# A change to a kernel

A Trainium2 kernel in raw Bass. Each change is traced through the code before it is run; then its result is given, and at the end why.

## The inputs

From the reference program:

~~~python
kernel_name = 'mk_decoder_preln_d1_seqx_r8_83f4bb'
~~~

The reference program's inputs, by name, type and shape:

~~~text
x: float32 [64, 64, 128]
ctx_768: float32 [64, 64, 96]
L0_attn_key: float32 [4, 256, 128]
L0_attn_value: float32 [4, 256, 128]
L0_attn_in_proj_weight: float32 [384, 128]
L0_attn_out_proj_weight: float32 [128, 128]
L0_xattn_Wq: float32 [128, 128]
L0_xattn_bq: float32 [128]
L0_xattn_Wk: float32 [96, 128]
L0_xattn_bk: float32 [128]
L0_xattn_Wv: float32 [96, 128]
L0_xattn_bv: float32 [128]
L0_xattn_W1: float32 [128, 256]
L0_xattn_b1: float32 [256]
L0_xattn_W2: float32 [256, 128]
L0_xattn_b2: float32 [128]
L0_ffn_wq: float32 [128, 128]
L0_ffn_wk: float32 [128, 128]
L0_ffn_wv: float32 [128, 128]
L0_ffn_wo: float32 [128, 128]
L0_ffn_w_router: float32 [128, 8]
L0_ffn_wg: float32 [8, 128, 384]
L0_ffn_wu: float32 [8, 128, 384]
L0_ffn_wd: float32 [8, 384, 128]
L0_ffn_g1: float32 [128]
L0_ffn_g2: float32 [128]
~~~

## The kernel

This version passes the check below. Parts that the changes do not touch are left out, as marked.

~~~python
from contextlib import ExitStack
import numpy as np
import concourse.bass as bass
from concourse import mybir
F32 = mybir.dt.float32
BF16 = mybir.dt.bfloat16
I32 = mybir.dt.int32
ALU = mybir.AluOpType
ACT = mybir.ActivationFunctionType
AX = mybir.AxisListType
P = 128
BATCH, SEQ, E, CE = 64, 64, 128, 96
HEADS, D = 16, 8
TOKENS = BATCH * SEQ
TILE, SUB = 512, 4
TILES = TOKENS // TILE
SUBS = TOKENS // P
EXPERTS, HIDDEN = 8, 384
HC = HIDDEN // P
FF = 256
W_GATE, W_UP, W_DOWN = 0, HIDDEN, 2 * HIDDEN
# ... lines 22 to 33 stand in the diff
SLOTS = 4
GROUPS = HEADS // SLOTS
ROWS = P // GROUPS
# ... lines 37 to 49 stand in the diff
def by_slot(w):
# ... lines 51 to 53 left out
def constants():
# ... lines 55 to 68 left out
    c[:, C_SIN:C_SIN + SEQ] = np.tile(np.repeat(np.sin(emb).T, SLOTS, axis=0), (GROUPS, 1))
    q, k = np.arange(P)[:, None] % SEQ, np.arange(SEQ)[None, :]
# ... lines 71 to 79 stand in the diff
JOBS = sorted(((t, k) for t in range(TILES) for k in range(KINDS)), key=lambda x: 3 * x[0] + 10 * x[1])
N_JOBS = len(JOBS)
TILE_OF, KIND_OF = [t for t, _ in JOBS], [k for _, k in JOBS]
JOB_OF = {x: n for n, x in enumerate(JOBS)}
DISTANCE = 4
assert all(JOB_OF[t, k + 1] - JOB_OF[t, k] >= DISTANCE for t in range(TILES) for k in range(KINDS - 1))
STEPS = {
# ... lines 87 to 92 left out
    -1: {SELF: (((), ()), (("oT",), ("wo",)), ((), ()), ((), ())),
         CROSS: (((), ()), (("oT",), ("h0",)), (("h1",), ()), (("ff",), ())),
# ... lines 95 to 105 stand in the diff
def first_steps():
    for name in ("st", "ap", "xT", "k", "q", "v"):
        yield name, 0
# ... lines 109 to 117 stand in the diff
            following = (n, p + 1) if p < SUB - 1 else (n + 1, 0)
            if following[0] < N_JOBS:
# ... lines 120 to 132 left out
        self.c, self.bank = c, c % BANKS
    def filled(self):
        return self.c + 1
    def drained(self):
        return self.c // BANKS + 1
# ... lines 138 to 153 left out
USES, NORMS = count_uses()
# ... lines 155 to 159 left out
def wait(eng, sem, value):
    if value > 0:
        eng.wait_ge(sem, value)
# ... lines 163 to 165 left out
def _build(nc, ctx, a, out):
    def sb(name, shape, dt=F32):
        return ctx.enter_context(nc.sbuf_tensor(name, shape, dt))
    def sem(name):
        return ctx.enter_context(nc.semaphore(name))
    const = sb("const", [P, C_ALL])
    ident = const[:, C_ID:C_ID + P]
# ... lines 173 to 189 left out
    small = sb("small", [P, 16])
# ... lines 191 to 199 stand in the diff
    rboth = [sb(f"rboth{r}", [P, SUB]) for r in range(2)]
# ... lines 201 to 204 left out
    oT = sb("oT", [P, TILE])
    h1T = sb("h1T", [P, 2, TILE])
    hT = sb("hT", [P, TILE])
    qT = [sb(f"qT{r}", [P, TILE]) for r in range(2)]
    kS = [sb(f"kS{r}", [P, TILE]) for r in range(2)]
    room = [sb(f"room{r}", [P, HEADS * TILE]) for r in range(2)]
    xs = [room[0][:, HALF * TILE + t * TILE:HALF * TILE + (t + 1) * TILE].rearrange("p (s e) -> p s e", s=SUB)
# ... lines 212 to 216 left out
    probsT = [sb(f"probsT{r}", [P, HEADS // 2, P]) for r in range(2)]
# ... lines 218 to 266 stand in the diff
    ps_o, ps_g = ring[0:2]
# ... lines 268 to 272 left out
    pool_const = sem("pool_const")
# ... lines 274 to 285 left out
    ring_filled = sem("ring_filled")
    ring_drained = [sem(f"ring_drained{r}") for r in range(BANKS)]
# ... lines 288 to 291 left out
    normed = sem("normed")
    third_rows = sem("third_rows")
    b2_added = sem("b2_added")
# ... lines 295 to 313 stand in the diff
    xbT_filled, xbT_copied = sem("xbT_filled"), sem("xbT_copied")
    gu_filled, tanh_ready, gated, h_ready = sem("gu_filled"), sem("tanh_ready"), sem("gated"), sem("h_ready")
# ... lines 316 to 430 stand in the diff
    def later(eng, sem_, value):
        if value > 0:
            eng.wait_ge(sem_, value)
    def there(i, c):
        return 0 <= i * UNROLL + c < USED
    g_bank = [banks[:, r, 0:HIDDEN] for r in range(2)]
    u_bank = [banks[:, 2 + r, 0:HIDDEN] for r in range(2)]
# ... lines 438 to 446 stand in the diff
            sl = slice(t * SUBS // PARTS, (t + 1) * SUBS // PARTS)
            for k in range(2):
                y_k = y_dram[k * TOKENS:(k + 1) * TOKENS].rearrange("(p s) e -> p s e", p=P)
                sp.dma_start(y_both[k][:, sl, :], y_k[:, sl, :]).then_inc(y_loaded[t], 16)
        for t in range(TILES):
# ... lines 452 to 494 stand in the diff
        pe.wait_ge(experts_loaded, 16 * (2 + HC))
        def expert(i, c):
            j = i * UNROLL + c
            at = expert_at[0:1, j:j + 1]
# ... lines 499 to 502 left out
        def rows_T(i, c):
# ... lines 504 to 510 stand in the diff
            pe.wait_ge(w_copied, j + 1)
# ... lines 512 to 530 left out
        def step(i, c):
            e = expert(i, c)
            if there(i, c + 3):
                rows_T(i, c + 3)
            if there(i, c + 2):
                gate_up(i, c + 2)
            down(i, c, e)
        blocks(step)
    def experts_act(act):
# ... lines 540 to 547 left out
        def rows_out(i, c):
# ... lines 549 to 551 left out
            nc.scalar.activation(xbT[c % 2], x_bank, ACT.Copy).then_inc(xbT_copied, 1)
        def tanh(i, c):
            j, r = i * UNROLL + c, c % 2
            act.wait_ge(gu_filled, j + 1)
# ... lines 556 to 562 stand in the diff
# ... lines 563 to 567 left out
        def step(i, c):
            if there(i, c + 3):
                rows_out(i, c + 3)
                hold_weights(i, c + 3)
            if there(i, c + 2):
                tanh(i, c + 2)
        blocks(step)
    def experts_dve(dve):
        V = nc.vector
        def gate(i, c):
# ... lines 578 to 582 left out
            V.tensor_tensor(hh[r], th[r], u_bank[r], ALU.mult).then_inc(h_ready, 1)
        def copy_y(i, c):
# ... lines 585 to 591 stand in the diff
            if there(i, c + 2):
# ... lines 593 to 618 stand in the diff
    c_t = a["ctx_768"].rearrange("b q e -> (b q) e").rearrange("(t s p) e -> t p s e", s=SUB, p=P)
    out_t = out.rearrange("b q e -> (b q) e").rearrange("(t s p) e -> t p s e", s=SUB, p=P)
    def column(name, lo=0):
        return a[name][lo:lo + P].rearrange("(p o) -> p o", o=1)
# ... lines 623 to 625 left out
    def _(sp):
# ... lines 627 to 632 left out
        first = [(w_given[:, 0:3, :], a["L0_attn_in_proj_weight"].rearrange("(k p) e -> p k e", p=P)),
                 (const[:], a["const"]), (w_given[:, 3, :], a["L0_attn_out_proj_weight"])]
        assert len(first) == N_FIRST_LOADS
        load_x(0)
        for dst, src in first:
# ... lines 638 to 651 left out
        for dst, src in loads:
            sp.dma_start(dst, src).then_inc(weights_loaded, 16)
        def spread_keys(n):
# ... lines 655 to 659 left out
            if KIND_OF[n] == ROTARY:
                sp.wait_ge(k_rotated, TILE_OF[n] + 1)
            else:
                u = used("k", n)
# ... lines 664 to 675 stand in the diff
            sp.dma_start(w_exp[:, :, W_UP:W_DOWN], a["L0_ffn_wu"].rearrange("x p h -> p x h"))\
# ... lines 677 to 689 left out
        for n in range(N_JOBS):
            if n + 2 < N_JOBS:
# ... lines 692 to 702 stand in the diff
        mm = nc.tensor.matmul
# ... lines 704 to 723 left out
        def transposes(ps_g, src, rows=P):
            for s in range(SUB):
                last = nc.tensor.transpose(ps_g[0:rows, s * P:(s + 1) * P], src[:, s, :], ident)
            return last
# ... lines 728 to 734 left out
        def drained(u):
            pe.wait_ge(ring_drained[u.bank], u.drained())
        def free(u):
            wait(pe, ring_drained[u.bank], u.drained() - 1)
        def use(name, n):
# ... lines 740 to 752 left out
            elif name in ("wo", "h0", "h1"):
                drained(used("oT", n))
            elif name == "ff":
                drained(used("h0", n))
# ... lines 757 to 762 stand in the diff
            if name == "xT":
                last = transposes(ps_g, xh)
            elif name == "cT":
                last = transposes(ps_g, cin[t % 2], CE)
# ... lines 767 to 773 stand in the diff
                    last = mm(ps_g[:, s * P:(s + 1) * P], oT[:, s * P:(s + 1) * P], w, start=True, stop=True)
# ... lines 775 to 782 left out
# ... lines 783 to 788 stand in the diff
                last = values(ps_g, src, w)
# ... lines 790 to 850 left out
# ... lines 851 to 862 stand in the diff
        def exps(n, p):
            pair = n * SUB + p
            if pair >= 2:
                act.wait_ge(ring_filled, used("att", *divmod(pair - 2, SUB)).filled())
# ... lines 867 to 888 left out
# ... lines 889 to 897 stand in the diff
            v = vbd[n % 2][:].rearrange("p (k c) -> p k c", c=2 * (D + 1))
            ps = ring[u.bank][:].rearrange("p (k c) -> p k c", c=D)
            for q in range(2):
                rows = slice(SEQ * q, SEQ * q + SEQ)
                last = nc.scalar.activation(v[rows, :, q * (D + 1):q * (D + 1) + D], ps[rows], ACT.Copy)
            last.then_inc(ring_drained[u.bank], 1)
        def use(name, n):
            kind, r = KIND_OF[n], n % 2
            if name == "ap":
                apply(n)
            elif name == "ap2":
# ... lines 909 to 915 stand in the diff
                values_out(u, n)
                return
            if name == "k":
                wait(act, kbd_loaded[r], 16 * SLOTS * (n // 2))
            act.wait_ge(ring_filled, u.filled())
            ps_g = ring[u.bank]
# ... lines 922 to 947 left out
        first = first_steps()
# ... lines 949 to 963 left out
        nc.scalar.activation(w_turned[:], turned, ACT.Copy).then_inc(setup_drained, 1)
        act.wait_ge(setup_filled, 3)
        nc.scalar.activation(w_f[:, 3:5, :], turned, ACT.Copy).then_inc(setup_drained, 1)
        walk(steps, nothing, nothing, nothing, exps)
# ... lines 968 to 978 stand in the diff
        def shift_scores(n, p):
            pair = n * SUB + p
            dve.wait_ge(scores_ready, pair + 1)
            V.reduce_max(rmax[p % 2][:].rearrange("p (g k) -> p g k", g=GROUPS), ps_s, AX.X).then_inc(rmax_ready, 1)
# ... lines 983 to 1012 left out
        def use(name, n):
            kind, t = KIND_OF[n], TILE_OF[n]
            if name == "st":
                if kind == SELF:
                    dve.wait_ge(x_loaded[t], 16)
                else:
                    u = used("wo" if kind == CROSS else "ff", JOB_OF[t, kind - 1])
                    dve.wait_ge(ring_drained[u.bank], u.drained())
                stats_of(NORMS["st", n], xs[t])
            elif name == "st2":
# ... lines 1023 to 1029 stand in the diff
                elif name == "wo" and kind == ROTARY:
                    wait(dve, base_ready, t)
# ... lines 1032 to 1037 left out
                ps_g = ring[u.bank]
                drained = ring_drained[u.bank]
                by_sub = ps_g[:].rearrange("p (s e) -> p s e", s=SUB)
                if name == "ff" or name == "wo" and kind == SELF:
# ... lines 1042 to 1050 stand in the diff
                     .then_inc(drained, 1)
# ... lines 1052 to 1056 left out
        first = first_steps()
        for name, n in first:
            use(name, n)
            if name == "ap":
# ... lines 1061 to 1068 stand in the diff
        V.tensor_copy(in_slots(w_xqk[0:CE, 1, :]), by_slot(w_x[0:CE, 1, :]))
        V.tensor_copy(in_slots(ident_slots[:]), by_slot(ident))
        for k in range(2):
            V.tensor_scalar(in_slots(w_f[:, k, :]), by_slot(w_given_f[:, k, :]), cols[:, 5:6], None, ALU.mult)
# ... lines 1073 to 1082 stand in the diff
    def _(pool):
        G = nc.gpsimd
# ... lines 1085 to 1091 left out
        def step(out_, x, y, op, last=None):
            wait(pool, pool_step, count[0])
            ins = G.tensor_tensor(out_, x, y, op)
            ins.then_inc(pool_step, 1)
            count[0] = count[0] + 1
            if last is not None:
                pool.wait_ge(pool_step, count[0])
                pool.sem_inc(last, 1)
# ... lines 1100 to 1127 left out
        def use(name, n):
# ... lines 1129 to 1133 left out
            elif name == "ap" and kind == CROSS:
                pool.wait_ge(normed, NORMS["st", n])
# ... lines 1136 to 1143 stand in the diff
                if name == "kr":
                    wait(pool, kbd_loaded[r], 16 * SLOTS * (n // 2))
                    G.tensor_tensor(kS[r][:], rope[:, 2, :], rope[:, 3, :], ALU.add).then_inc(k_rotated, 1)
# ... lines 1147 to 1151 left out
        first = first_steps()
# ... lines 1153 to 1160 left out
        for r in range(2):
            v = vbd[r][:].rearrange("p (k c) -> p k c", c=2 * (D + 1))
            for q in range(2):
                rows = slice(SEQ * q, SEQ * q + SEQ)
                last = G.memset(v[rows, :, q * (D + 1) + D:q * (D + 1) + D + 1], 1.0)
        last.then_inc(pool_const, 1)
        pool.wait_ge(pool_const, 1)
        G.memset(kbd[0][:, SLOTS // 2:, :], 0.0).then_inc(keys_cleared[0], 1)
# ... lines 1169 to 1176 stand in the diff
          "L0_xattn_W1", "L0_xattn_b1", "L0_xattn_W2", "L0_xattn_b2",
# ... lines 1178 to 1193 left out
~~~

## The check

Each version is built for the chip and then run in the instruction-level simulator with its race detector on. The run must end, and the outputs must be finite and agree with the reference within bounds. A version can fail by a data race, a semaphore race, a deadlock, NaN or inf, wrong values, a read of memory that it has not written, or a refusal by the build. The simulator fills memory that was never written with NaN and refuses most reads of bytes that still belong to an earlier tile. The race detector takes semaphore waits and drains, with what follows from them, as order. Queue order serves between TensorE's matmuls and transposes, except in the row-tile case below; on another engine it does not order a compute instruction's write after an earlier compute instruction's read, whatever the distance. It also counts as data races, when nothing orders them, two engines on one PSUM bank and 32-partition quadrant, reads included; two matmuls from different row tiles of one tiling mode into one bank and quadrant; and two Pool instructions in which different Q7 cores both read or both write the same 16 partitions, the cores being counted from each operand's start partition. A wait on an engine's compute instruction covers its earlier compute instructions. Most reads of SBUF or PSUM bytes last written under another tensor's name are refused, padding included.

## Change 1, to the kernel above

~~~diff
--- before.py
+++ after.py
@@ -22,12 +22,11 @@
 W_ALL = W_DOWN + HC * E
 USED = (2 * TOKENS + EXPERTS * (P - 1)) // P
 BLOCKS = USED + 1
-CHOICES = 2 * SUBS
-CHUNK = 16
 UNROLL = 8
+DUMMIES = USED - 2 * TOKENS // P
+REGION = TOKENS // P + 1
+ROW = E + 2
 HELD = 4
-TURNS = BLOCKS // UNROLL
-assert BLOCKS == TURNS * UNROLL
 SCALE = float(D) ** -0.5
 VW = HEADS * (D + 1)
 HALF = HEADS // 2
@@ -37,13 +36,11 @@
 QUARTER = P // 4
 BANKS = 4
 C_ID, C_ROT, C_LOW, C_COS, C_SIN, C_MASK, C_IOTA, C_BLK = 0, 128, 256, 384, 448, 512, 576, 584
-C_COL = C_BLK + BLOCKS
-C_SPARE = C_COL + 1
-C_WIDE = C_SPARE + BLOCKS
-C_HEAD = C_WIDE + P
-C_ALL = C_HEAD
+C_ROW = C_BLK + BLOCKS
+C_PAD = C_ROW + 2 * SUBS
+C_ALL = C_PAD + EXPERTS + DUMMIES
 N_FIRST_LOADS, N_LOADS = 3, 18
-EXPORT = 2 * 16
+MOVED = 2 * SUB * 16
 def slot_row(c):
     h, d = divmod(c, D)
     return h // SLOTS * ROWS + d * SLOTS + h % SLOTS
@@ -71,9 +68,10 @@
     c[:, C_MASK:C_MASK + SEQ] = np.where(k > q, -1e30, 0.0)
     c[:, C_IOTA:C_IOTA + EXPERTS] = np.arange(EXPERTS)
     c[:, C_BLK:C_BLK + BLOCKS] = np.arange(BLOCKS)
-    c[:, C_COL] = np.arange(P)
-    c[:, C_SPARE:C_SPARE + BLOCKS] = 2 * TOKENS + P * np.arange(BLOCKS)[None, :] + np.arange(P)[:, None]
-    c[:, C_WIDE:C_WIDE + P] = np.arange(P)
+    p, sub = np.arange(P)[:, None], np.arange(SUBS)[None, :]
+    for k in range(2):
+        c[:, C_ROW + k * SUBS:C_ROW + (k + 1) * SUBS] = k * TOKENS + p * SUBS + sub
+    c[:, C_PAD:C_PAD + EXPERTS + DUMMIES] = 2 * TOKENS + P * np.arange(EXPERTS + DUMMIES)[None, :] + p
     return c
 SELF, CROSS, ROTARY = range(3)
 KINDS = 3
@@ -95,11 +93,15 @@
          ROTARY: (((), ()), (("oT",), ("wo", "st2")), ((), ("ap2",)), ((), ("hT",)))},
     -2: {SELF: (((), ()), ((), ()), ((), ()), ((), ())),
          CROSS: (((), ()), ((), ()), ((), ()), ((), ())),
-         ROTARY: (((), ("lg",)), ((), ()), ((), ()), ((), ()))},
+         ROTARY: (((), ("lg",)), ((), ("rk",)), ((), ("s0",)), ((), ("s1",)))},
+    -3: {SELF: (((), ()), ((), ()), ((), ()), ((), ())),
+         CROSS: (((), ()), ((), ()), ((), ()), ((), ())),
+         ROTARY: (((), ()), ((), ("s2", "s3")), ((), ()), ((), ()))},
 }
-NOT_ON_PE = ("st", "ap", "ap3", "st2", "ap2")
+MOVES = ("s0", "s1", "s2", "s3")
+NOT_ON_PE = ("st", "ap", "ap3", "st2", "ap2") + MOVES
 def steps_at(n, p, place):
-    for away in (-2, -1, 1, 2):
+    for away in (-3, -2, -1, 1, 2):
         if 0 <= n + away < N_JOBS:
             for name in STEPS[away][KIND_OF[n + away]][p][place]:
                 yield name, n + away
@@ -109,9 +111,19 @@
     for name in ("st", "ap", "xT", "k"):
         yield name, 1
 def last_steps():
-    yield "lg", N_JOBS - 2
-    for name in ("oT", "wo", "st2", "ap2", "hT", "lg"):
-        yield name, N_JOBS - 1
+    last = N_JOBS - 1
+    yield "lg", last - 1
+    yield "s2", last - 2
+    yield "s3", last - 2
+    yield "oT", last
+    yield "wo", last
+    yield "rk", last - 1
+    yield "st2", last
+    yield "ap2", last
+    for name in MOVES:
+        yield name, last - 1
+    for name in ("hT", "lg", "rk") + MOVES:
+        yield name, last
 def walk(steps, scores, shift, attend, exps):
     for n in range(N_JOBS):
         for p in range(SUB):
@@ -191,9 +203,9 @@
     fres = [sb(f"fres{r}", [P, SUB, E]) for r in range(4)]
     cin = [sb(f"cin{r}", [P, SUB, CE]) for r in range(2)]
     xh = sb("xh", [P, SUB, E])
-    hn = sb("hn", [P, SUB, E])
+    moved = [sb(f"moved{r}", [P, 2, SUB, ROW]) for r in range(2)]
+    hn = [moved[r][:, 0, :, 0:E] for r in range(2)]
     hres = sb("hres", [P, SUB, E])
-    base = sb("base", [P, SUB, E])
     stats = sb("stats", [P, SUB, 6])
     mv = [sb(f"mv{r}", [P, SUB, 2]) for r in range(2)]
     rstd = [sb(f"rstd{r}", [P, SUB]) for r in range(2)]
@@ -218,49 +230,45 @@
     rmax = [sb(f"rmax{r}", [P, HEADS]) for r in range(2)]
     rden = [sb(f"rden{r}", [P, HEADS]) for r in range(2)]
     att = [sb(f"att{r}", [P, SUB, E]) for r in range(2)]
-    lg_all = sb("lg_all", [P, SUBS, EXPERTS])
     ones = sb("ones", [P, P])
-    wide_b = sb("wide_b", [P, P], BF16)
     warm = sb("warm", [P, 1])
-    big = EXPERTS * SUBS
-    spare, route = room[0][:], room[1][:]
-    def grid(k):
-        return route[:, k * big:(k + 1) * big].rearrange("p (s e) -> p s e", e=EXPERTS)
-    oh0, oh1, sel3, less, keyed, second, scan0, scan1, rank = [grid(k) for k in range(9)]
-    sel = route[:, 2 * big:3 * big]
-    line = [route[:, 9 * big + k * SUBS:9 * big + (k + 1) * SUBS] for k in range(9)]
-    top0, top1, idx0, idx1, gap, w1st, wsum = line[:7]
-    weight0, weight1 = sb("weight0", [P, SUBS]), sb("weight1", [P, SUBS])
-    pos_f = sb("pos_f", [P, CHOICES])
-    pos_i = sb("pos_i", [P, 3, CHOICES], I32)
-    row_f, blk_f = sb("row_f", [P, CHOICES]), sb("blk_f", [P, CHOICES])
-    found = sb("found", [P, 7, BLOCKS])
-    gather_rows = sb("gather_rows", [P, BLOCKS], I32)
-    scatter_rows = sb("scatter_rows", [P, BLOCKS], I32)
-    counts_i = sb("counts_i", [P, EXPERTS], I32)
-    blocks_i = sb("blocks_i", [P, EXPERTS], I32)
-    blocks_f = sb("blocks_f", [P, 3, EXPERTS])
-    first_row = sb("first_row", [P, EXPERTS])
+    logits = sb("logits", [P, SUB, EXPERTS])
+    top = sb("top", [P, 2, SUB])
+    first_at = sb("first_at", [P, 2, SUB])
+    less, keyed, second = [sb(name, [P, SUB, EXPERTS]) for name in ("less", "keyed", "second")]
+    chosen = sb("chosen", [P, 2, SUB, EXPERTS])
+    sel = sb("sel", [P, SUB, EXPERTS])
+    carried = sb("carried", [P, SUB + 1, EXPERTS])
+    at_expert = sb("at_expert", [P, 2, SUB, EXPERTS])
+    pos_f = sb("pos_f", [P, 2, SUB])
+    pos_i = [sb(f"pos_i{r}", [P, 2, SUB], I32) for r in range(2)]
+    gap, w1st, wsum = [sb(name, [P, SUB]) for name in ("gap", "w1st", "wsum")]
+    region_at = sb("region_at", [P, EXPERTS])
+    last_row = sb("last_row", [P, EXPERTS])
+    pad_at = sb("pad_at", [1, EXPERTS], I32)
+    counts_i = sb("counts_i", [1, EXPERTS], I32)
+    blocks_i = sb("blocks_i", [1, EXPERTS], I32)
+    blocks_f = sb("blocks_f", [1, 4, EXPERTS])
     expert_at = sb("expert_at", [1, BLOCKS], I32)
-    past = route[0:1, 12 * big:12 * big + BLOCKS * EXPERTS].rearrange("p (j e) -> p j e", e=EXPERTS)
-    past_sum = route[0:1, 15 * big:15 * big + BLOCKS]
+    base_at = sb("base_at", [1, BLOCKS], I32)
+    past = sb("past", [1, 2, BLOCKS, EXPERTS])
+    past_sum = sb("past_sum", [1, 3, BLOCKS])
+    pads = room[0][:, SLOTS * TILE:SLOTS * TILE + (EXPERTS + DUMMIES) * ROW].rearrange("p (k c) -> p k c", c=ROW)
+    spare = room[1][:]
     def spare_pair(at, n):
         return [spare[:, at + r * n:at + (r + 1) * n] for r in range(2)]
-    xb = [spare[:, r * P:(r + 1) * P] for r in range(UNROLL)]
-    yb = [spare[:, (UNROLL + r) * P:(UNROLL + r + 1) * P] for r in range(UNROLL)]
-    xbT = spare_pair(2 * UNROLL * P, P)
-    th, hh = [spare_pair(2 * (UNROLL + 1) * P + 2 * k * HIDDEN, HIDDEN) for k in range(2)]
-    held_at = 2 * (UNROLL + 1) * P + 4 * HIDDEN
+    xb = [spare[:, r * ROW:(r + 1) * ROW] for r in range(UNROLL)]
+    yb_at = UNROLL * ROW
+    yb = [spare[:, yb_at + r * P:yb_at + (r + 1) * P] for r in range(UNROLL)]
+    xbT_at = yb_at + UNROLL * P
+    xbT = spare_pair(xbT_at, P)
+    th, hh = [spare_pair(xbT_at + 2 * P + 2 * k * HIDDEN, HIDDEN) for k in range(2)]
+    held_at = xbT_at + 2 * P + 4 * HIDDEN
     w_held = [spare[:, held_at + r * W_DOWN:held_at + (r + 1) * W_DOWN] for r in range(HELD)]
     y_both = [spare[:, k * SUBS * E:(k + 1) * SUBS * E].rearrange("p (s e) -> p s e", e=E) for k in range(2)]
-    residual = route[:, 16 * big:].rearrange("p (s e) -> p s e", e=E)
-    row_hot = route[:, 16 * big:].bitcast(BF16).rearrange("p (m r) -> p m r", r=P)
-    half_blk = CHOICES * BLOCKS // 2
-    blk_hot = spare[:, 0:half_blk].bitcast(BF16).rearrange("p (m j) -> p m j", j=BLOCKS)
-    blk_code = spare[:, half_blk:3 * half_blk].bitcast(BF16).rearrange("p (m t j) -> p m t j", t=2, j=BLOCKS)
-    hn_dram = nc.dram_tensor("hn_dram", [P, SUBS, E], F32).ap()
-    base_dram = nc.dram_tensor("base_dram", [P, SUBS, E], F32).ap()
-    y_dram = nc.dram_tensor("y_dram", [2 * TOKENS + BLOCKS * P, E], F32).ap()
+    residual = room[0][:, HALF * TILE:].rearrange("p (s e) -> p s e", e=E)
+    moved_dram = nc.dram_tensor("moved_dram", [(EXPERTS * REGION + DUMMIES) * P, ROW], F32).ap()
+    y_dram = nc.dram_tensor("y_dram", [2 * TOKENS + (EXPERTS + DUMMIES) * P, E], F32).ap()
     banks = ctx.enter_context(nc.psum_tensor("ps_s", [P, GROUPS, 512], F32))
     ps_s = banks[:, :, 0:SLOTS * SEQ].rearrange("p g (k s) -> p g k s", k=SLOTS)
     ring = [ctx.enter_context(nc.psum_tensor(f"ring{r}", [P, 512], F32)) for r in range(BANKS)]
@@ -295,19 +303,18 @@
     q_rotated = sem("q_rotated")
     k_rotated = sem("k_rotated")
     base_ready = sem("base_ready")
-    exported = sem("exported")
     dve_chain = sem("dve_chain")
     sel_ready = sem("sel_ready")
-    ranks_ready = sem("ranks_ready")
     gap_ready = sem("gap_ready")
     weight_ready = sem("weight_ready")
+    doubled = sem("doubled")
+    rows_known = sem("rows_known")
+    rows_moved = [sem(f"rows_moved{r}") for r in range(2)]
+    pads_zero = sem("pads_zero")
+    pads_ready = sem("pads_ready")
+    pads_known = sem("pads_known")
+    pads_stored = sem("pads_stored")
     experts_known = sem("experts_known")
-    rows_known = sem("rows_known")
-    blocks_hot = [sem(f"blocks_hot{c}") for c in range(CHOICES // CHUNK)]
-    rows_hot = sem("rows_hot")
-    coded = sem("coded")
-    inverted = sem("inverted")
-    addresses_ready = sem("addresses_ready")
     gate_up_ready = sem("gate_up_ready")
     xb_loaded = [sem(f"xb_loaded{r}") for r in range(UNROLL)]
     y_stored = [sem(f"y_stored{r}") for r in range(UNROLL)]
@@ -316,115 +323,91 @@
     w_copied = sem("w_copied")
     y_filled, y_copied = sem("y_filled"), sem("y_copied")
     PARTS = 8
-    base_loaded = sem("base_loaded")
     y_loaded = [sem(f"y_loaded{t}") for t in range(PARTS)]
-    weights_known = sem("weights_known")
-    weighed = sem("weighed")
     first_added = sem("first_added")
     summed = sem("summed")
     stored = sem("stored")
     def used(*key):
         return USES[key]
-    def route_dve(dve):
+    chain = [0]
+    def in_turn(dve, ins):
+        chain[0] += 1
+        ins.then_inc(dve_chain, 1)
+        dve.wait_ge(dve_chain, chain[0])
+    def choose_dve(dve, n):
+        V, t, u = nc.vector, TILE_OF[n], used("lg", n)
+        iota = const[:, C_IOTA:C_IOTA + EXPERTS].unsqueeze(1).broadcast_to([P, SUB, EXPERTS])
+        def wide(x):
+            return x.unsqueeze(2).broadcast_to([P, SUB, EXPERTS])
+        dve.wait_ge(ring_filled, u.filled())
+        V.tensor_copy(logits[:], ring[u.bank][:, 0:SUB * EXPERTS].rearrange("p (s e) -> p s e", s=SUB))\
+         .then_inc(ring_drained[u.bank], 1)
+        dve.wait_ge(ring_drained[u.bank], u.drained())
+        for k, src in enumerate((logits, second)):
+            in_turn(dve, V.reduce_max(top[:, k, :], src[:], AX.X))
+            in_turn(dve, V.tensor_tensor(less[:], src[:], wide(top[:, k, :]), ALU.is_lt))
+            in_turn(dve, V.scalar_tensor_tensor(keyed[:], less[:], float(EXPERTS), iota, ALU.mult, ALU.add))
+            in_turn(dve, V.tensor_reduce(first_at[:, k, :], keyed[:], AX.X, ALU.min))
+            in_turn(dve, V.tensor_tensor(chosen[:, k], iota, wide(first_at[:, k, :]), ALU.is_equal))
+            if k == 0:
+                in_turn(dve, V.scalar_tensor_tensor(second[:], chosen[:, 0], -1e30, logits[:], ALU.mult, ALU.add))
+        wait(dve, weight_ready, t)
+        V.tensor_tensor(gap[:], top[:, 1, :], top[:, 0, :], ALU.subtract).then_inc(gap_ready, 1)
+        V.tensor_copy(carried[:, 0, :], region_at[:] if t == 0 else carried[:, SUB, :])
+        in_turn(dve, V.tensor_tensor(sel[:], chosen[:, 0], chosen[:, 1], ALU.add))
+        for s in range(SUB):
+            add = V.tensor_tensor(carried[:, s + 1, :], carried[:, s, :], sel[:, s, :], ALU.add)
+            if s < SUB - 1:
+                in_turn(dve, add)
+            else:
+                add.then_inc(sel_ready, 1)
+    def place_dve(dve, n):
+        V, t, u = nc.vector, TILE_OF[n], used("rk", n)
+        dve.wait_ge(ring_filled, u.filled())
+        rank = ring[u.bank][:, 0:SUB * EXPERTS].rearrange("p (s e) -> p s e", s=SUB)
+        if t == TILES - 1:
+            in_turn(dve, V.tensor_copy(last_row[:], ring[u.bank][:, SUB * EXPERTS:(SUB + 1) * EXPERTS]))
+        V.tensor_tensor(at_expert[:], chosen[:], rank.unsqueeze(1).broadcast_to([P, 2, SUB, EXPERTS]), ALU.mult)\
+         .then_inc(ring_drained[u.bank], 1)
+        dve.wait_ge(ring_drained[u.bank], u.drained())
+        in_turn(dve, V.reduce_sum(pos_f[:], at_expert[:], AX.X))
+        r = t % 2
+        wait(dve, rows_moved[r], MOVED * (t // 2))
+        V.tensor_copy(pos_i[r][:], pos_f[:])
+        rows = const[:, C_ROW:C_ROW + 2 * SUBS].rearrange("p (k s) -> p k s", k=2)[:, :, t * SUB:(t + 1) * SUB]
+        V.tensor_copy(moved[r][:].bitcast(I32)[:, :, :, E], rows)
+        dve.wait_ge(weight_ready, t + 1)
+        in_turn(dve, V.tensor_scalar(wsum[:], w1st[:], 2.0, 2.0, ALU.mult, ALU.add))
+        in_turn(dve, V.reciprocal(moved[r][:, 0, :, E + 1], wsum[:]))
+        V.tensor_tensor(moved[r][:, 1, :, E + 1], w1st[:], moved[r][:, 0, :, E + 1], ALU.mult).then_inc(rows_known, 1)
+    def tables_dve(dve):
         V = nc.vector
-        n = [0]
-        def step(ins):
-            n[0] += 1
-            ins.then_inc(dve_chain, 1)
-            dve.wait_ge(dve_chain, n[0])
-        iota = const[:, C_IOTA:C_IOTA + EXPERTS].unsqueeze(1).broadcast_to([P, SUBS, EXPERTS])
-        def wide(x):
-            return x.unsqueeze(2).broadcast_to([P, SUBS, EXPERTS])
-        for src, top, idx, oh in ((lg_all[:], top0, idx0, oh0), (second, top1, idx1, oh1)):
-            step(V.reduce_max(top, src, AX.X))
-            step(V.tensor_tensor(less, src, wide(top), ALU.is_lt))
-            step(V.scalar_tensor_tensor(keyed, less, float(EXPERTS), iota, ALU.mult, ALU.add))
-            step(V.tensor_reduce(idx, keyed, AX.X, ALU.min))
-            step(V.tensor_tensor(oh, iota, wide(idx), ALU.is_equal))
-            if src is not second:
-                step(V.scalar_tensor_tensor(second, oh, -1e30, src, ALU.mult, ALU.add))
-        V.tensor_tensor(sel3, oh0, oh1, ALU.add).then_inc(sel_ready, 1)
-        V.tensor_tensor(gap, top1, top0, ALU.subtract).then_inc(gap_ready, 1)
-        dve.wait_ge(ranks_ready, 1)
-        within = ps_g[:, 0:big].rearrange("p (s e) -> p s e", e=EXPERTS)
-        total = ps_g[:, big:2 * big].rearrange("p (s e) -> p s e", e=EXPERTS)
-        step(V.tensor_copy(scan0, total))
-        src, dst = scan0, scan1
-        for k in (1, 2, 4, 8, 16):
-            V.tensor_copy(dst[:, 0:k, :], src[:, 0:k, :])
-            step(V.tensor_tensor(dst[:, k:, :], src[:, k:, :], src[:, 0:SUBS - k, :], ALU.add))
-            src, dst = dst, src
-        step(V.tensor_scalar(counts_i[:], src[:, SUBS - 1, :], float(P - 1), None, ALU.add))
-        step(V.tensor_scalar(blocks_i[:], counts_i[:], 7, None, ALU.logical_shift_right))
-        step(V.tensor_copy(blocks_f[:, 0, :], blocks_i[:]))
-        a0, b0 = 0, 1
+        V.tensor_copy(pad_at[:], last_row[0:1, :]).then_inc(pads_known, 1)
+        in_turn(dve, V.tensor_scalar(counts_i[:], last_row[0:1, :], float(P - 1), None, ALU.add))
+        in_turn(dve, V.tensor_scalar(blocks_i[:], counts_i[:], 7, None, ALU.logical_shift_right))
+        in_turn(dve, V.tensor_copy(blocks_f[:, 3, :], blocks_i[:]))
+        first = const[0:1, C_IOTA:C_IOTA + EXPERTS]
+        in_turn(dve, V.scalar_tensor_tensor(blocks_f[:, 3, :], first, -float(REGION), blocks_f[:, 3, :],
+                                            ALU.mult, ALU.add))
+        a0, b0 = 3, 0
         for k in (1, 2, 4):
             V.tensor_copy(blocks_f[:, b0, 0:k], blocks_f[:, a0, 0:k])
-            step(V.tensor_tensor(blocks_f[:, b0, k:], blocks_f[:, a0, k:], blocks_f[:, a0, 0:EXPERTS - k], ALU.add))
-            a0, b0 = b0, (2 if k == 1 else a0)
+            in_turn(dve, V.tensor_tensor(blocks_f[:, b0, k:], blocks_f[:, a0, k:], blocks_f[:, a0, 0:EXPERTS - k],
+                                         ALU.add))
+            a0, b0 = b0, 1 - b0
         ends = blocks_f[:, a0, :]
-        step(V.tensor_copy(blocks_f[:, b0, :], blocks_i[:]))
-        step(V.tensor_tensor(first_row[:], ends, blocks_f[:, b0, :], ALU.subtract))
-        step(V.tensor_scalar(first_row[:], first_row[:], float(P), None, ALU.mult))
-        step(V.tensor_tensor(rank, src, total, ALU.subtract))
-        step(V.tensor_tensor(rank, rank, within, ALU.add))
-        step(V.tensor_tensor(rank, rank, first_row[:].unsqueeze(1).broadcast_to([P, SUBS, EXPERTS]), ALU.add))
-        for k, oh in enumerate((oh0, oh1)):
-            step(V.tensor_tensor(keyed, oh, rank, ALU.mult))
-            step(V.reduce_sum(pos_f[:, k * SUBS:(k + 1) * SUBS], keyed, AX.X))
-        step(V.tensor_copy(pos_i[:, 0, :], pos_f[:]))
-        step(V.tensor_scalar(pos_i[:, 1, :], pos_i[:, 0, :], 7, None, ALU.logical_shift_right))
-        step(V.tensor_scalar(pos_i[:, 2, :], pos_i[:, 0, :], P - 1, None, ALU.bitwise_and))
-        step(V.tensor_copy(blk_f[:], pos_i[:, 1, :]))
-        V.tensor_copy(row_f[:], pos_i[:, 2, :]).then_inc(rows_known, 1)
-        dve.wait_ge(rows_known, 1)
-        for c in range(CHOICES // CHUNK):
-            ms = range(c * CHUNK, (c + 1) * CHUNK)
-            if c < CHOICES // CHUNK // 2:
-                for m in ms:
-                    last = V.tensor_scalar(blk_hot[:, m, :], wide_b[:, 0:BLOCKS], blk_f[:, m:m + 1], None, ALU.is_equal)
-                last.then_inc(blocks_hot[c], 1)
-            for m in ms:
-                V.tensor_scalar(row_hot[:, m, :], wide_b[:], row_f[:, m:m + 1], None, ALU.is_equal)
-            dve.wait_ge(blocks_hot[c], 1)
-            V.tensor_scalar(blk_code[:, ms[0]:ms[-1] + 1, 0, :], blk_hot[:, ms[0]:ms[-1] + 1, :],
-                            const[:, C_COL:C_COL + 1], None, ALU.mult).then_inc(rows_hot, 1)
-        step(V.tensor_tensor(past, const[0:1, C_BLK:C_BLK + BLOCKS].unsqueeze(2).broadcast_to([1, BLOCKS, EXPERTS]),
-                             ends[0:1, :].unsqueeze(1).broadcast_to([1, BLOCKS, EXPERTS]), ALU.is_ge))
-        step(V.reduce_sum(past_sum, past, AX.X))
-        V.tensor_scalar(expert_at[:], past_sum, float(EXPERTS - 1), float(W_ALL), ALU.min, ALU.mult)\
-         .then_inc(experts_known, 1)
-        dve.wait_ge(inverted, 1)
-        partition, code = ps_o[:, 0:BLOCKS], ps_o[:, BLOCKS:2 * BLOCKS]
-        unused, second_choice, subtile, sub_f, gather_f, target, extra = [found[:, k, :] for k in range(7)]
-        V.tensor_scalar(unused, code, 0.0, None, ALU.is_equal)
-        V.tensor_scalar(second_choice, code, float(SUBS), None, ALU.is_gt)
-        step(V.tensor_scalar(subtile, code, -1.0, 0.0, ALU.add, ALU.max))
-        V.tensor_tensor(extra, unused, const[:, C_SPARE:C_SPARE + BLOCKS], ALU.mult)
-        step(V.scalar_tensor_tensor(sub_f, second_choice, -float(SUBS), subtile, ALU.mult, ALU.add))
-        step(V.scalar_tensor_tensor(gather_f, partition, float(SUBS), sub_f, ALU.mult, ALU.add))
-        V.tensor_copy(gather_rows[:], gather_f).then_inc(addresses_ready, 1)
-        step(V.scalar_tensor_tensor(target, second_choice, float(TOKENS), gather_f, ALU.mult, ALU.add))
-        V.tensor_tensor(scatter_rows[:], target, extra, ALU.add).then_inc(addresses_ready, 1)
-        dve.wait_ge(weight_ready, 1)
-        step(V.tensor_scalar(wsum, w1st, 1.0, None, ALU.add))
-        step(V.reciprocal(weight0[:], wsum))
-        V.tensor_tensor(weight1[:], w1st, weight0[:], ALU.mult).then_inc(weights_known, 1)
-    def invert_act(act):
-        for c in range(CHOICES // CHUNK):
-            act.wait_ge(blocks_hot[c], 1)
-            for m in range(c * CHUNK, (c + 1) * CHUNK):
-                last = nc.scalar.activation(blk_code[:, m, 1, :], blk_hot[:, m, :], ACT.Copy, scale=float(m + 1))
-            last.then_inc(coded, 1)
-    def invert_pe(pe):
-        for c in range(CHOICES // CHUNK):
-            pe.wait_ge(rows_hot, c + 1)
-            pe.wait_ge(coded, c + 1)
-            for m in range(c * CHUNK, (c + 1) * CHUNK):
-                last = nc.tensor.matmul(ps_o[:, 0:2 * BLOCKS], row_hot[:, m, :],
-                                        blk_code[:, m].rearrange("p t j -> p (t j)"),
-                                        start=(m == 0), stop=(m == CHOICES - 1))
-        last.then_inc(inverted, 1)
+        in_turn(dve, V.tensor_scalar(blocks_f[:, 2, :], blocks_f[:, 3, :], -1.0, float(REGION), ALU.mult, ALU.add))
+        block = const[0:1, C_BLK:C_BLK + BLOCKS]
+        def wide(x):
+            return x.unsqueeze(1).broadcast_to([1, BLOCKS, EXPERTS])
+        in_turn(dve, V.tensor_tensor(past[:, 0], block.unsqueeze(2).broadcast_to([1, BLOCKS, EXPERTS]), wide(ends),
+                                     ALU.is_ge))
+        V.reduce_sum(past_sum[:, 0], past[:, 0], AX.X)
+        in_turn(dve, V.tensor_tensor(past[:, 1], past[:, 0], wide(blocks_f[:, 2, :]), ALU.mult))
+        in_turn(dve, V.reduce_sum(past_sum[:, 1], past[:, 1], AX.X))
+        V.tensor_scalar(expert_at[:], past_sum[:, 0], float(EXPERTS - 1), float(W_ALL), ALU.min, ALU.mult)
+        in_turn(dve, V.tensor_tensor(past_sum[:, 2], past_sum[:, 1], block, ALU.add))
+        V.tensor_scalar(base_at[:], past_sum[:, 2], float(P), None, ALU.mult).then_inc(experts_known, 1)
     def blocks(step):
         for j in range(USED):
             step(*divmod(j, UNROLL))
@@ -438,9 +421,20 @@
     x_bank = ps_o[:, 0:P]
     y_bank = [ring[2 + r][:, 0:E] for r in range(2)]
     def experts_sp(sp):
-        sp.wait_ge(exported, EXPORT * TILES)
-        sp.wait_ge(inverted, 1)
-        sp.dma_start(residual, base_dram).then_inc(base_loaded, 16)
+        sp.wait_ge(pads_known, 1)
+        for e in range(EXPERTS):
+            at = sp.value_load(pad_at[0:1, e:e + 1], min_val=0, max_val=(EXPERTS * REGION - 1) * P)
+            sp.dma_start(moved_dram[bass.ds(at, P), :], pads[:, e, :]).then_inc(pads_stored, 16)
+        sp.wait_ge(experts_known, 1)
+        for r in range(2):
+            sp.wait_ge(rows_moved[r], MOVED * TILES // 2)
+        sp.wait_ge(pads_stored, 16 * (EXPERTS + DUMMIES))
+        for j in range(USED):
+            r = j % UNROLL
+            if j >= UNROLL:
+                sp.wait_ge(y_stored[r], 16 * (j // UNROLL))
+            at = sp.value_load(base_at[0:1, j:j + 1], min_val=0, max_val=(EXPERTS * REGION + DUMMIES - 1) * P)
+            sp.dma_start(xb[r], moved_dram[bass.ds(at, P), :]).then_inc(xb_loaded[r], 16)
         for r in range(UNROLL):
             sp.wait_ge(y_stored[r], 16 * ((USED - r + UNROLL - 1) // UNROLL))
         for t in range(PARTS):
@@ -452,43 +446,14 @@
             sp.wait_ge(summed, t + 1)
             sp.dma_start(out_t[t], residual[:, t * SUB:(t + 1) * SUB, :]).then_inc(stored, 16)
         sp.wait_ge(stored, 16 * TILES)
-    def invert_pool(pool):
-        pool.wait_ge(rows_known, 1)
-        for c in range(CHOICES // CHUNK // 2, CHOICES // CHUNK):
-            for m in range(c * CHUNK, (c + 1) * CHUNK):
-                last = nc.gpsimd.tensor_scalar(blk_hot[:, m, :], wide_b[:, 0:BLOCKS], blk_f[:, m:m + 1], None,
-                                               ALU.is_equal)
-            last.then_inc(blocks_hot[c], 1)
     def experts_pool(pool):
         G = nc.gpsimd
-        hn_rows = hn_dram.rearrange("p s e -> (p s) e")
-        def column(table, i, c):
-            j = i * UNROLL + c
-            return table[:, j:j + 1]
-        def gather(i, c):
-            r = c % UNROLL
-            G.indirect_dma_start(out=xb[r], out_offset=None, in_=hn_rows,
-                                 in_offset=bass.IndirectOffsetOnAxis(ap=column(gather_rows, i, c), axis=0))\
-             .then_inc(xb_loaded[r], 16)
-        def scatter(i, c):
-            r = c % UNROLL
+        for j in range(USED):
+            r = j % UNROLL
+            pool.wait_ge(y_copied, j + 1)
             G.indirect_dma_start(out=y_dram, in_=yb[r], in_offset=None,
-                                 out_offset=bass.IndirectOffsetOnAxis(ap=column(scatter_rows, i, c), axis=0))\
-            .then_inc(y_stored[r], 16)
-        pool.wait_ge(exported, EXPORT * TILES)
-        pool.wait_ge(addresses_ready, 2)
-        for c in range(UNROLL):
-            gather(0, c)
-        for j in range(USED):
-            i, c = divmod(j, UNROLL)
-            if there(i, c + UNROLL):
-                pool.wait_ge(xbT_filled, j + 1)
-                gather(i, c + UNROLL)
-            if there(i, c - 1):
-                pool.wait_ge(y_copied, j)
-                scatter(i, c - 1)
-        pool.wait_ge(y_copied, USED)
-        scatter(*divmod(USED - 1, UNROLL))
+                                 out_offset=bass.IndirectOffsetOnAxis(ap=xb[r].bitcast(I32)[:, E:E + 1], axis=0))\
+             .then_inc(y_stored[r], 16)
     def experts_pe(pe):
         mm = nc.tensor.matmul
         pe.wait_ge(experts_known, 1)
@@ -504,7 +469,7 @@
             r = c % UNROLL
             pe.wait_ge(xb_loaded[r], (i + c // UNROLL) * 16 + 16)
             later(pe, xbT_copied, i * UNROLL + c)
-            nc.tensor.transpose(x_bank, xb[r], ident).then_inc(xbT_filled, 1)
+            nc.tensor.transpose(x_bank, xb[r][:, 0:E], ident).then_inc(xbT_filled, 1)
         def gate_up(i, c):
             j, r = i * UNROLL + c, c % 2
             pe.wait_ge(xbT_copied, j + 1)
@@ -556,7 +521,6 @@
             later(act, h_ready, j - 1)
             nc.scalar.activation(th[r], g_bank[r], ACT.Tanh, scale=0.5).then_inc(tanh_ready, 1)
         act.wait_ge(experts_known, 1)
-        act.wait_ge(inverted, 1)
         act.wait_ge(gate_up_ready, 1)
         for c in range(3):
             hold_weights(0, c)
@@ -585,7 +549,7 @@
             r = c % UNROLL
             dve.wait_ge(y_filled, i * UNROLL + c + 1)
             later(dve, y_stored[r], (i + c // UNROLL) * 16)
-            V.tensor_scalar(yb[r], y_bank[c % 2], 0.5, None, ALU.mult).then_inc(y_copied, 1)
+            V.tensor_scalar(yb[r], y_bank[c % 2], xb[r][:, E + 1:E + 2], None, ALU.mult).then_inc(y_copied, 1)
         gate(0, 0)
         gate(0, 1)
         def step(i, c):
@@ -593,26 +557,15 @@
                 gate(i, c + 2)
             copy_y(i, c)
         blocks(step)
-    def weigh_act(act):
-        y1 = y_both[1]
-        act.wait_ge(weights_known, 1)
-        for s in range(SUBS):
-            if s % (SUBS // PARTS) == 0:
-                act.wait_ge(y_loaded[s // (SUBS // PARTS)], 32)
-            nc.scalar.activation(y1[:, s, :], y1[:, s, :], ACT.Copy, scale=weight1[:, s:s + 1]).then_inc(weighed, 1)
     def combine_dve(dve):
         V = nc.vector
-        dve.wait_ge(base_loaded, 16)
+        dve.wait_ge(base_ready, TILES)
         y0, y1 = y_both
         for t in range(TILES):
-            for s in range(t * SUB, (t + 1) * SUB):
-                if s % (SUBS // PARTS) == 0:
-                    dve.wait_ge(y_loaded[s // (SUBS // PARTS)], 32)
-                V.scalar_tensor_tensor(y0[:, s, :], y0[:, s, :], weight0[:, s:s + 1], residual[:, s, :],
-                                       ALU.mult, ALU.add).then_inc(first_added, 1)
-            dve.wait_ge(weighed, (t + 1) * SUB)
-            dve.wait_ge(first_added, (t + 1) * SUB)
             sl = slice(t * SUB, (t + 1) * SUB)
+            dve.wait_ge(y_loaded[t], 32)
+            V.tensor_tensor(y0[:, sl, :], y0[:, sl, :], residual[:, sl, :], ALU.add).then_inc(first_added, 1)
+            dve.wait_ge(first_added, t + 1)
             V.tensor_tensor(residual[:, sl, :], y0[:, sl, :], y1[:, sl, :], ALU.add).then_inc(summed, 1)
     block = ctx.enter_context(nc.Block())
     x_t = a["x"].rearrange("b q e -> (b q) e").rearrange("(t s p) e -> t p s e", s=SUB, p=P)
@@ -664,12 +617,11 @@
                 sp.wait_ge(ring_drained[u.bank], u.drained())
             for k in range(SLOTS):
                 sp.dma_start(kbd[r][k:P:SLOTS, k, :], kS[r][k:P:SLOTS, :]).then_inc(kbd_loaded[r], 16)
-        def export(t):
-            sl = slice(t * SUB, t * SUB + SUB)
-            sp.wait_ge(normed, NORMS["st2", JOB_OF[t, ROTARY]])
-            sp.dma_start(hn_dram[:, sl, :], hn[:]).then_inc(exported, 16)
-            sp.wait_ge(base_ready, t + 1)
-            sp.dma_start(base_dram[:, sl, :], base[:]).then_inc(exported, 16)
+        def store_dummies():
+            sp.wait_ge(pads_ready, 1)
+            for k in range(DUMMIES):
+                rows = (EXPERTS * REGION + k) * P
+                sp.dma_start(moved_dram[rows:rows + P, :], pads[:, EXPERTS + k, :]).then_inc(pads_stored, 16)
         def load_experts():
             sp.dma_start(w_exp[:, :, W_GATE:W_UP], a["L0_ffn_wg"].rearrange("x p h -> p x h"))\
               .then_inc(experts_loaded, 16)
@@ -692,11 +644,9 @@
                 spread_keys(n + 2)
             if n == 1:
                 load_experts()
-            if n > 0 and KIND_OF[n - 1] == ROTARY:
-                export(TILE_OF[n - 1])
+                store_dummies()
             if n + 3 < N_JOBS and KIND_OF[n + 3] == CROSS and TILE_OF[n + 3] >= 2:
                 load_ctx(TILE_OF[n + 3])
-        export(TILES - 1)
         experts_sp(sp)
     @block.tensor
     def _(pe):
@@ -757,6 +707,9 @@
                 drained(used("h1", n))
             elif name == "lg":
                 drained(used("hT", n))
+            elif name == "rk":
+                pe.wait_ge(sel_ready, t + 1)
+                pe.wait_ge(pool_const, 2)
             else:
                 drained(used("cT" if kind == CROSS and name != "q" else "xT", n))
             free(u)
@@ -767,7 +720,7 @@
             elif name == "oT":
                 last = transposes(ps_g, att[r])
             elif name == "hT":
-                last = transposes(ps_g, hn)
+                last = transposes(ps_g, hn[t % 2])
             elif name == "wo":
                 w = w_a[:, 3, :] if kind == SELF else w_f[:, 5, :]
                 for s in range(SUB):
@@ -783,6 +736,13 @@
             elif name == "lg":
                 for s in range(SUB):
                     last = mm(ps_g[:, s * EXPERTS:(s + 1) * EXPERTS], hT[:, s * P:(s + 1) * P], w_r[:],
+                              start=True, stop=True)
+            elif name == "rk":
+                rank = ps_g[:, 0:SUB * EXPERTS].rearrange("p (s e) -> p s e", s=SUB)
+                mm(rank, const[:, C_LOW:C_LOW + P], sel[:], start=True, stop=False)
+                last = mm(rank, ones[:], carried[:, 0:SUB, :], start=False, stop=True)
+                if t == TILES - 1:
+                    last = mm(ps_g[:, SUB * EXPERTS:(SUB + 1) * EXPERTS], ones[:], carried[:, SUB, :],
                               start=True, stop=True)
             elif name == "v":
                 src, w = {SELF: (xT, w_a[:, 2, :]), CROSS: (cT, w_x[0:CE, 2, :]), ROTARY: (xT, w_f[:, 2, :])}[kind]
@@ -851,12 +811,8 @@
         setup_rotated()
         scores(0, 0)
         walk(steps, scores, nothing, attend, transpose_scores)
-        pe.wait_ge(sel_ready, 1)
         for r in range(BANKS):
             pe.wait_ge(ring_drained[r], (N_USES - r + BANKS - 1) // BANKS)
-        mm(ps_g[:, 0:SUBS * EXPERTS], const[:, C_LOW:C_LOW + P], sel[:], start=True, stop=True)
-        mm(ps_g[:, 256:512], ones[:], sel[:], start=True, stop=True).then_inc(ranks_ready, 1)
-        invert_pe(pe)
         experts_pe(pe)
     @block.scalar
     def _(act):
@@ -889,9 +845,9 @@
         def apply_rms(n):
             m, t = NORMS["st2", n], TILE_OF[n]
             act.wait_ge(factors_ready, m)
-            wait(act, exported, EXPORT * t)
+            wait(act, rows_moved[t % 2], MOVED * (t // 2))
             for s in range(SUB):
-                last = nc.scalar.activation(hn[:, s, :], hres[:, s, :], ACT.Copy, scale=rstd[m % 2][:, s:s + 1])
+                last = nc.scalar.activation(hn[t % 2][:, s, :], hres[:, s, :], ACT.Copy, scale=rstd[m % 2][:, s:s + 1])
             last.then_inc(normed, 1)
         def values_out(u, n):
             act.wait_ge(ring_filled, u.filled())
@@ -909,7 +865,10 @@
                 apply_rms(n)
             elif name == "ap3":
                 apply_third(n)
-            if name in ("st", "ap", "ap3", "st2", "ap2", "wo", "ff", "lg", "qr", "kr") or (kind == ROTARY and name in ("q", "k")):
+            elif name == "rk":
+                act.wait_ge(gap_ready, TILE_OF[n] + 1)
+                nc.scalar.activation(w1st[:], gap[:], ACT.Exp).then_inc(weight_ready, 1)
+            if name in MOVES or name in ("st", "ap", "ap3", "st2", "ap2", "wo", "ff", "lg", "rk", "qr", "kr") or (kind == ROTARY and name in ("q", "k")):
                 return
             u = used(name, n)
             if name == "v":
@@ -968,11 +927,7 @@
         act.wait_ge(experts_loaded, 16 * (2 + HC))
         nc.scalar.activation(w_exp[:, :, 0:W_DOWN], w_exp[:, :, 0:W_DOWN], ACT.Copy, scale=cols[:, 6:7])\
           .then_inc(gate_up_ready, 1)
-        act.wait_ge(gap_ready, 1)
-        nc.scalar.activation(w1st[:], gap[:], ACT.Exp).then_inc(weight_ready, 1)
-        invert_act(act)
         experts_act(act)
-        weigh_act(act)
     @block.vector
     def _(dve):
         V = nc.vector
@@ -1023,7 +978,11 @@
                 u = used("wo", n)
                 dve.wait_ge(ring_drained[u.bank], u.drained())
                 stats_of(NORMS["st2", n], hres)
-            elif name in ("wo", "ff", "lg", "qr", "kr") or (kind == ROTARY and name in ("q", "k")):
+            elif name == "lg":
+                choose_dve(dve, n)
+            elif name == "rk":
+                place_dve(dve, n)
+            elif name in ("wo", "ff", "qr", "kr") or (kind == ROTARY and name in ("q", "k")):
                 u = used(name, n)
                 if name == "ff":
                     dve.wait_ge(b2_added, t + 1)
@@ -1042,9 +1001,6 @@
                     V.tensor_tensor(xs[t], by_sub, xs[t], ALU.add).then_inc(drained, 1)
                 elif name == "wo":
                     V.tensor_tensor(hres[:], by_sub, fres[t % 4][:], ALU.add).then_inc(drained, 1)
-                elif name == "lg":
-                    V.tensor_copy(lg_all[:, t * SUB:t * SUB + SUB, :],
-                                  ps_g[:, 0:SUB * EXPERTS].rearrange("p (s e) -> p s e", s=SUB)).then_inc(drained, 1)
                 else:
                     k = ("q", "qr", "k", "kr").index(name)
                     V.tensor_tensor(by_seq(rope[:, k, :]), by_seq(ps_g[:]), table(C_SIN if k % 2 else C_COS), ALU.mult)\
@@ -1061,8 +1017,8 @@
                 break
         dve.wait_ge(first_loaded, 16 * N_FIRST_LOADS)
         V.tensor_copy(identb[:], ident)
-        V.tensor_copy(wide_b[:], const[:, C_WIDE:C_WIDE + P])
         V.tensor_copy(maskb[:], const[:, C_MASK:C_MASK + SEQ]).then_inc(casts_ready, 1)
+        V.tensor_scalar(region_at[:], const[:, C_IOTA:C_IOTA + EXPERTS], float(REGION), None, ALU.mult)
         steps(first)
         dve.wait_ge(weights_loaded, 16 * N_LOADS)
         V.tensor_copy(in_slots(w_xqk[:, 0, :]), by_slot(w_x[:, 0, :]))
@@ -1073,10 +1029,10 @@
         V.tensor_scalar(w_f[:, 2, :], w_f[:, 2, :], cols[:, 5:6], None, ALU.mult)
         V.tensor_scalar(w_r[:], w_r[:], cols[:, 6:7], None, ALU.mult).then_inc(const_ready, 1)
         shift_scores(0, 0)
+        dve.wait_ge(pads_zero, 1)
+        V.tensor_copy(pads.bitcast(I32)[:, :, E], const[:, C_PAD:C_PAD + EXPERTS + DUMMIES]).then_inc(pads_ready, 1)
         walk(steps, nothing, shift_scores, normalise, nothing)
-        u = used("lg", N_JOBS - 1)
-        dve.wait_ge(ring_drained[u.bank], u.drained())
-        route_dve(dve)
+        tables_dve(dve)
         experts_dve(dve)
         combine_dve(dve)
     @block.gpsimd
@@ -1136,8 +1092,18 @@
                 G.tensor_tensor(xs[t], xs[t], b2[:].unsqueeze(1).broadcast_to([P, SUB, E]),
                                 ALU.add).then_inc(b2_added, 1)
             elif name == "ap2":
-                wait(pool, exported, EXPORT * t)
-                G.tensor_tensor(base[:], hres[:], xs[t], ALU.add).then_inc(base_ready, 1)
+                G.tensor_tensor(xs[t], hres[:], xs[t], ALU.add).then_inc(base_ready, 1)
+                pool.wait_ge(normed, NORMS["st2", n])
+                wait(pool, rows_moved[t % 2], MOVED * (t // 2))
+                G.tensor_copy(moved[t % 2][:, 1, :, 0:E], hn[t % 2]).then_inc(doubled, 1)
+            elif name in MOVES:
+                s = MOVES.index(name)
+                pool.wait_ge(rows_known, t + 1)
+                pool.wait_ge(doubled, t + 1)
+                for k in range(2):
+                    G.indirect_dma_start(out=moved_dram, in_=moved[t % 2][:, k, s, :], in_offset=None,
+                                         out_offset=bass.IndirectOffsetOnAxis(ap=pos_i[t % 2][:, k, s:s + 1], axis=0))\
+                     .then_inc(rows_moved[t % 2], 16)
             elif name in ("qr", "kr"):
                 u = used(name, n)
                 pool.wait_ge(ring_drained[u.bank], u.drained())
@@ -1169,8 +1135,8 @@
         steps(first)
         G.memset(kbd[1], 0.0).then_inc(keys_cleared[1], 1)
         G.memset(ones[:], 1.0).then_inc(pool_const, 1)
+        G.memset(pads, 0.0).then_inc(pads_zero, 1)
         walk(steps, nothing, nothing, nothing, nothing)
-        invert_pool(pool)
         experts_pool(pool)
 INPUTS = ["x", "ctx_768", "L0_attn_in_proj_weight", "L0_attn_out_proj_weight",
           "L0_xattn_Wq", "L0_xattn_bq", "L0_xattn_Wk", "L0_xattn_bk", "L0_xattn_Wv", "L0_xattn_bv",
~~~

### Trace

1. Hunks in order.
- Constants: DUMMIES, REGION, ROW, C_ROW and C_PAD replace the chunk constants and the spare and wide columns; MOVED is new.
- STEPS: `rk` and moves `s0`..`s3` are added, with a -3 row and new last_steps.
- Buffers: `moved[2]` holds `hn` as a view; `base` and the routing grids go; `pads` lies in room[0]; `spare` becomes room[1]; `residual` is room[0]'s upper half; DRAM `moved_dram` is new.
- Semaphores: rows_moved, pads_*, doubled and others replace the inversion ones.
- DVE: choose, place and tables replace route. SP loads xb; Pool only scatters. The weight multiplies y in copy_y.
- SP loses export and gains store_dummies. PE gains `rk`. ACT runs one exp per tile. Pool `ap2` writes xs[t] in place and copies hn.

2. Numbers. USED = (8192+1016)//128 = 71, BLOCKS 72, DUMMIES 7, REGION 33, ROW 130. MOVED = 2*4*16 = 128, which is eight DMAs of 16 per tile. `moved_dram` has 271*128 rows. An expert gets at most 4096 rows plus 128 pad rows, 4224 = 33*128, so a pad store stays within its region.

3. Is the rank right? `carried[:, 0, :]` starts as 33e on every partition, and the `ones` matmul sums 128 of them into 33*128*e, the region's first row. Later subtiles add earlier `sel` over all partitions, and C_LOW adds lower partitions, as the old `within` did. Two matmuls accumulate, `start=True, stop=False` then `start=False`; the extra last-tile one starts after that group closes, in columns 32:40. Correct in one bank.

4. Tables. blocks_i = (33*128e + count + 127) >> 7 = 33e + nb, and the scalar_tensor_tensor takes off 33e. The scan goes 3→0, 0→1, 1→0, and `ends` is slot 0. Slot 2 becomes 33 - nb. Base block of j is j + sum of (33 - nb) over finished experts: for expert m, 33m + (j - start). Past the total it is 264 + (j - total), at most 264 + 6. That is the last dummy, and it matches the max_val. For pad_at, e = 7 gives at most 29568 + 4096 = 33664 = 263*128, again within max_val.

5. Are all rows that xb loads written? The last block of an expert lacks at most 127 rows and its pad store gives 128. Dummy blocks come from store_dummies. SP waits `rows_moved[r]` to 512 (four tiles each) and `pads_stored` to 16*15 = 240, each the full total. The pad's column E comes from C_PAD, distinct rows up to 8192 + 1919, inside y_dram; column E+1 is the memset's zero. Closed.

6. Job order: R0 is job 11, then R1 14, R2 16, R3 18, R4..R7 jobs 20..23. The tight case is the consecutive tail. In job 23: lg(21) at p0; s2,s3(20) then rk(21) at p1; ap2(22) at p2. `ap2` of R6 waits rows_moved[0] >= 128*3, which needs R4's s3, issued one place earlier on Pool. For R7, last_steps issues s2,s3 of R5 before ap2 of the last job. place(R6) waits the same 384, and place(R7) needs R5. No cycle appears; each wait looks back.

7. Can a slot count be met by the wrong increments? Tile t's moves wait `rows_known` t+1, incremented after place(t) passed its own slot wait. ACT's wait precedes them through `normed`, then hT, lg and rk. Pool's wait stands earlier on its own queue. So each threshold is met only by complete earlier tiles.

8. choose and place hazards. `gap` is overwritten after weight_ready t, so after exp(t-1). `w1st`: exp(t+1) waits gap_ready t+2, a DVE instruction after place(t)'s last read, and that wait covers earlier DVE work. `sel` and `carried` are rewritten after place(t) waited ring_filled of rk(t). The unwaited `carried[:, 0, :]` copy is covered by the next in_turn. The last add of `carried[:, SUB, :]` is covered by place's in_turn waits before the next copy. Ring increments: one for lg, one for rk; the last_row copy completes before the draining instruction.

9. `moved`: ACT writes columns 0:E of half 0, Pool copies to half 1 after `normed`, DVE writes columns E and E+1. These are disjoint. Moves wait both rows_known and doubled. PE's hT reads hn and is ordered before the slot's next write through rk, rows_known and the moves.

10. Pool's in-place xs: `G.tensor_tensor(xs[t], hres[:], xs[t], ALU.add)`. Earlier readers feed the attention and the residual that lead to hres. The wait on hres itself lies in left-out Pool lines, and the old ap2 had the same operand reads. `residual` is columns 4096.., with subtiles 4t..4t+3 exactly xs[t], the same tensor name; combine waits base_ready 8. DVE's next write of hres still waits base_ready.

11. `pads` takes room[0] columns 2048..3998, below xs at 4096. kbd indices `[k:P:SLOTS, k, :]` with SLOTS 4 and TILE 512 suggest kbd ends at 2048; its definition is left out. The memset increments pads_zero; DVE writes column E, increments pads_ready, and SP stores at n = 1. Pool reaches its memset after first steps, which need nothing from SP's n = 1 work. No cycle.

12. room[1] as spare: xb 1040, yb to 2064, xbT to 2320, th and hh to 3856, w_held to 6928, under 8192. Writers wait experts_known or follow it; experts_known follows the last rk fill, hence PE's last kbd[1] read. y_both loads follow every y_stored.

13. Expert loop. j = 8 loads xb[0] after y_stored[0] reaches 16. That scatter read the offset from xb[0], and DVE's weight and PE's transpose lie before it through y_copied and y_filled. At j = 70, r = 6, the wait is 128. Final waits: r = 6 gets 9*16, r = 7 gets 8*16. DVE and the scatter see xb_loaded through PE. No hole.

14. Legality. The pointer scalar is [P,1] fp32 in SBUF with a single PSUM tensor. Integer row bits pass through DMA as bytes. Pool touches no PSUM, and the Trainium skill bars only that. at_expert has one PSUM input, the rank. y weight is 1/(2+2w), carrying the former 0.5.

15. Is DRAM order a race? Scatters to distinct rows of moved_dram run together with pad stores, and scatters to y_dram overlapped in the earlier version too. Row sets are disjoint, so no actual bytes are shared.

16. SBUF: moved adds 8320 bytes and past 4608 per partition, while about 10 KiB goes; growth is near 5.5 KiB, and the total cannot be formed from the printed lines.

17. Weighing: no certain fault was found. The riskiest new access is the reuse of `moved` slots by ACT, Pool and DVE, closed by `wait(act, rows_moved[t % 2], MOVED * (t // 2))` and its twins. Remaining doubt: pads against unseen room[0] views, and space. The forecast is a pass.

Verdict before the run: it passes the check (chance of passing: 77 in 100).

### Result

The version passed the check. It also gave the right result on a Trainium2 chip.

## Why change 1 passed

A near version failed with a semaphore race:

~~~text
SemaphoreRace: Activation (I-12544) waits for semaphore $149 rows_moved >= 128, which can be met by Pool (I-17026) (incremented it to 16), Pool (I-17029) (incremented it to 32), Pool (I-17034) (incremented it to 48), Pool (I-17037) (incremented it to 64), Pool (I-17064) (incremented it to 80), Pool (I-17067) (incremented it to 96), Pool (I-17072) (incremented it to 112), Pool (I-17075) (incremented it to 128) and also by Pool (I-17137) (incremented it to 144), Pool (I-17140) (incremented it to 160), Pool (I-17148) (incremented it to 176), Pool (I-17151) (incremented it to 192), Pool (I-17172) (incremented it to 208), Pool (I-17175) (incremented it to 224), Pool (I-17180) (incremented it to 2 [cut]
~~~

From that version to this one:

~~~diff
--- before.py
+++ after.py
@@ -310,5 +310,5 @@
     doubled = sem("doubled")
     rows_known = sem("rows_known")
-    rows_moved = sem("rows_moved")
+    rows_moved = [sem(f"rows_moved{r}") for r in range(2)]
     pads_zero = sem("pads_zero")
     pads_ready = sem("pads_ready")
@@ -373,5 +373,5 @@
         in_turn(dve, V.reduce_sum(pos_f[:], at_expert[:], AX.X))
         r = t % 2
-        wait(dve, rows_moved, MOVED * (t - 1))
+        wait(dve, rows_moved[r], MOVED * (t // 2))
         V.tensor_copy(pos_i[r][:], pos_f[:])
         rows = const[:, C_ROW:C_ROW + 2 * SUBS].rearrange("p (k s) -> p k s", k=2)[:, :, t * SUB:(t + 1) * SUB]
@@ -427,5 +427,6 @@
             sp.dma_start(moved_dram[bass.ds(at, P), :], pads[:, e, :]).then_inc(pads_stored, 16)
         sp.wait_ge(experts_known, 1)
-        sp.wait_ge(rows_moved, MOVED * TILES)
+        for r in range(2):
+            sp.wait_ge(rows_moved[r], MOVED * TILES // 2)
         sp.wait_ge(pads_stored, 16 * (EXPERTS + DUMMIES))
         for j in range(USED):
@@ -845,5 +846,5 @@
             m, t = NORMS["st2", n], TILE_OF[n]
             act.wait_ge(factors_ready, m)
-            wait(act, rows_moved, MOVED * (t - 1))
+            wait(act, rows_moved[t % 2], MOVED * (t // 2))
             for s in range(SUB):
                 last = nc.scalar.activation(hn[t % 2][:, s, :], hres[:, s, :], ACT.Copy, scale=rstd[m % 2][:, s:s + 1])
@@ -1094,5 +1095,5 @@
                 G.tensor_tensor(xs[t], hres[:], xs[t], ALU.add).then_inc(base_ready, 1)
                 pool.wait_ge(normed, NORMS["st2", n])
-                wait(pool, rows_moved, MOVED * (t - 1))
+                wait(pool, rows_moved[t % 2], MOVED * (t // 2))
                 G.tensor_copy(moved[t % 2][:, 1, :, 0:E], hn[t % 2]).then_inc(doubled, 1)
             elif name in MOVES:
@@ -1103,5 +1104,5 @@
                     G.indirect_dma_start(out=moved_dram, in_=moved[t % 2][:, k, s, :], in_offset=None,
                                          out_offset=bass.IndirectOffsetOnAxis(ap=pos_i[t % 2][:, k, s:s + 1], axis=0))\
-                     .then_inc(rows_moved, 16)
+                     .then_inc(rows_moved[t % 2], 16)
             elif name in ("qr", "kr"):
                 u = used(name, n)
~~~

The weak point is the reuse of the two `moved` slots. ACT, Pool and DVE rewrite slot t % 2 while Pool's indirect DMAs of the tile before may still be in flight. The line that holds is `wait(act, rows_moved[t % 2], MOVED * (t // 2))`, with its DVE and Pool twins and `.then_inc(rows_moved[t % 2], 16)`.

MOVED is 2*4*16 = 128, one tile's eight DMAs. Tile t adds to its slot's semaphore only after `rows_known` reaches t + 1, and DVE raises that after its own slot wait. ACT's wait precedes it through `normed`, hT, lg and rk; Pool's stands earlier on its queue. So 128*(t // 2) can only mean that all earlier tiles of that parity have finished.

The near version had one `rows_moved` and waited for `MOVED * (t - 1)`. The message shows ACT's `>= 128` met by eight increments to 128 and also by ones from 144 upwards: likely tile 2's wait, with tiles 0 and 1 as the two sets. Nothing orders the increments of tile 1's moves behind that wait or behind those of tile 0's, so they can supply part of the count. The Trainium skill's DMA page gives the rule: one semaphore per in-flight slot, not one per stream.

The trace in hindsight. Step 7 decided it: "each threshold is met only by complete earlier tiles", the property that the near version lacked. The job order in step 6 and the block counts in steps 2, 4, 5, 12 and 13 recount correctly.

Step 14 has false words: "the Trainium skill bars only that". The skill also requires a semaphore wait where a Pool instruction reads partitions that another Q7 core wrote in the preceding one. Its "y weight is 1/(2+2w)" holds for the first choice only; the second gets w/(2+2w).

Step 10 leaned on left-out Pool lines and on the old `ap2`; step 11 guessed where kbd ends; step 15 leaned partly on the earlier version. The pass settles those doubts and step 16's space total for this version.

To carry over. Where a double-buffered slot is freed by DMA completions, check that the next tile's DMAs cannot add to the semaphore awaited unless their increments are ordered after the wait or after the increments it counts. With two tiles in flight, give each slot its own semaphore and count only that slot's earlier tiles.
